# Batch and step numbering of the pipelined driver, and the semaphores that report the small weight and bias loads and the output stores

A Trainium2 kernel in raw Bass, reviewed for correctness before it was run.

## The reference

~~~python
import numpy as np
import jax
import jax.numpy as jnp
def _softmax(x, axis=-1):
    return jax.nn.softmax(x, axis=axis)
def _gelu(x):
    return jax.nn.gelu(x, approximate=True)
def _silu(x):
    return jax.nn.silu(x)
def _sigmoid(x):
    return jax.nn.sigmoid(x)
def _layernorm(x, axis=-1, eps=1e-05):
    m = jnp.mean(x, axis=axis, keepdims=True)
    v = jnp.var(x, axis=axis, keepdims=True)
    return (x - m) / jnp.sqrt(v + eps)
def _scatter_add(tgt, idx, src, axis=0):
    return tgt.at[idx].add(src)
def _segment_sum(src, seg, n):
    return jax.ops.segment_sum(src, seg, n)
kernel_name = 'mk_recurrent_d1_jaxref_r4_34a3f0'
def setup_inputs(seed: int=0):
    np.random.seed(seed)
    _w = jnp.asarray
    def _L0_attn_setup():
        import jax, jax.numpy as jnp
        import numpy as np
        EPS = 1e-06
        def _l2_norm(t):
            inv = 1.0 / jnp.linalg.norm(t, ord=2, axis=-2)
            return t * inv[:, None, :]
        key = jax.random.key(seed)
        ks = jax.random.split(key, 8)
        B, C, D = (16, 512, 256)
        s = 1.0 / np.sqrt(D)
        return {'x': jax.random.normal(ks[0], (B, C, D), dtype=jnp.float32), 'Wq': jax.random.normal(ks[1], (D, D), dtype=jnp.float32) * s, 'bq': jnp.zeros((D,), dtype=jnp.float32), 'Wk': jax.random.normal(ks[2], (D, D), dtype=jnp.float32) * s, 'bk': jnp.zeros((D,), dtype=jnp.float32), 'Wv': jax.random.normal(ks[3], (D, D), dtype=jnp.float32) * s, 'bv': jnp.zeros((D,), dtype=jnp.float32), 'gamma': jax.random.normal(ks[4], (1,), dtype=jnp.float32) * 0.1}
    _L0_attn_in = _L0_attn_setup()
    def _L0_ffn_setup():
        import jax, jax.numpy as jnp
        import numpy as np
        BLOCK = 16
        _GRID = jnp.array([0.0, 0.5, 1.0, 1.5, 2.0, 3.0, 4.0, 6.0], dtype=jnp.float32)
        _MID = jnp.array([0.25, 0.75, 1.25, 1.75, 2.5, 3.5, 5.0], dtype=jnp.float32)
        def fp4_quant_dequant(x):
            shape = x.shape
            xb = x.reshape(shape[:-1] + (shape[-1] // BLOCK, BLOCK))
            scale = jnp.max(jnp.abs(xb), axis=-1, keepdims=True) / 6.0
            scale = jnp.maximum(scale, jnp.float32(1e-12))
            xn = xb / scale
            idx = jnp.searchsorted(_MID, jnp.abs(xn))
            q = _GRID[idx] * jnp.sign(xn) * scale
            return q.reshape(shape)
        def fp4_linear(x, w):
            xq = fp4_quant_dequant(x)
            wq = fp4_quant_dequant(w)
            return jnp.einsum('bsk,nk->bsn', xq, wq)
        key = jax.random.key(seed)
        k1, k2, k3, k4 = jax.random.split(key, 4)
        H, I = (256, 704)
        x = jax.random.normal(k1, (4, 1024, H), dtype=jnp.float32)
        w_gate = jax.random.normal(k2, (I, H), dtype=jnp.float32) * 0.02
        w_up = jax.random.normal(k3, (I, H), dtype=jnp.float32) * 0.02
        w_down = jax.random.normal(k4, (H, I), dtype=jnp.float32) * 0.02
        return {'x': x, 'w_gate': w_gate, 'w_up': w_up, 'w_down': w_down}
    _L0_ffn_in = _L0_ffn_setup()
    _d = {'L0_attn_x': _L0_attn_in['x'], 'L0_attn_Wq': _L0_attn_in['Wq'], 'L0_attn_bq': _L0_attn_in['bq'], 'L0_attn_Wk': _L0_attn_in['Wk'], 'L0_attn_bk': _L0_attn_in['bk'], 'L0_attn_Wv': _L0_attn_in['Wv'], 'L0_attn_bv': _L0_attn_in['bv'], 'L0_attn_gamma': _L0_attn_in['gamma'], 'L0_ffn_w_gate': _L0_ffn_in['w_gate'], 'L0_ffn_w_up': _L0_ffn_in['w_up'], 'L0_ffn_w_down': _L0_ffn_in['w_down']}
    _x0 = _d['L0_attn_x']
    _d['L0_attn_x'] = jax.random.normal(jax.random.fold_in(jax.random.key(seed), 1), (4, 2048, 256), dtype=_x0.dtype)
    del _x0
    return _d
def reference(L0_attn_x, L0_attn_Wq, L0_attn_bq, L0_attn_Wk, L0_attn_bk, L0_attn_Wv, L0_attn_bv, L0_attn_gamma, L0_ffn_w_gate, L0_ffn_w_up, L0_ffn_w_down):
    def _L0_attn_ref(x, Wq, bq, Wk, bk, Wv, bv, gamma):
        import jax, jax.numpy as jnp
        import numpy as np
        EPS = 1e-06
        def _l2_norm(t):
            inv = 1.0 / jnp.linalg.norm(t, ord=2, axis=-2)
            return t * inv[:, None, :]
        B, C, L = x.shape
        Q = x @ Wq.T + bq
        K = x @ Wk.T + bk
        V = x @ Wv.T + bv
        Q = jnp.transpose(_l2_norm(Q), (0, 2, 1))
        K = _l2_norm(K)
        tailor_sum = 1.0 / (L + jnp.einsum('bnc,bc->bn', Q, jnp.sum(K, axis=-1) + EPS))
        value_sum = jnp.sum(V, axis=-1)[:, :, None]
        matrix = jnp.einsum('bmn,bcn->bmc', K, V)
        matrix_sum = value_sum + jnp.einsum('bnm,bmc->bcn', Q, matrix)
        weight_value = matrix_sum * tailor_sum[:, None, :]
        return x + gamma * weight_value
    def _L0_ffn_ref(x, w_gate, w_up, w_down):
        import jax, jax.numpy as jnp
        import numpy as np
        BLOCK = 16
        _GRID = jnp.array([0.0, 0.5, 1.0, 1.5, 2.0, 3.0, 4.0, 6.0], dtype=jnp.float32)
        _MID = jnp.array([0.25, 0.75, 1.25, 1.75, 2.5, 3.5, 5.0], dtype=jnp.float32)
        def fp4_quant_dequant(x):
            shape = x.shape
            xb = x.reshape(shape[:-1] + (shape[-1] // BLOCK, BLOCK))
            scale = jnp.max(jnp.abs(xb), axis=-1, keepdims=True) / 6.0
            scale = jnp.maximum(scale, jnp.float32(1e-12))
            xn = xb / scale
            idx = jnp.searchsorted(_MID, jnp.abs(xn))
            q = _GRID[idx] * jnp.sign(xn) * scale
            return q.reshape(shape)
        def fp4_linear(x, w):
            xq = fp4_quant_dequant(x)
            wq = fp4_quant_dequant(w)
            return jnp.einsum('bsk,nk->bsn', xq, wq)
        gate = fp4_linear(x, w_gate)
        y = fp4_linear(x, w_up)
        h = jax.nn.silu(gate) * y
        return fp4_linear(h, w_down)
    x = L0_attn_x
    xn = _layernorm(x, axis=-1)
    s = _L0_attn_ref(xn, L0_attn_Wq, L0_attn_bq, L0_attn_Wk, L0_attn_bk, L0_attn_Wv, L0_attn_bv, L0_attn_gamma)
    g = _silu(_L0_ffn_ref(xn, L0_ffn_w_gate, L0_ffn_w_up, L0_ffn_w_down))
    x = x + s * g
    return x
_drawn_inputs = setup_inputs
def setup_inputs(seed=0):
    import zlib
    import numpy as np
    out = dict(_drawn_inputs(seed))
    spreads = {'L0_attn_bq': (0.0, 0.8), 'L0_attn_bk': (0.0, 0.8), 'L0_attn_bv': (0.0, 0.8)}
    factors = {'L0_attn_Wq': 8.0,
     'L0_attn_Wk': 8.0,
     'L0_attn_Wv': 8.0,
     'L0_ffn_w_gate': 3.967,
     'L0_ffn_w_up': 3.855,
     'L0_ffn_w_down': 3.838}
    for name, (base, spread) in spreads.items():
        noise = np.random.default_rng([zlib.crc32(name.encode()), seed]).standard_normal(out[name].shape)
        drawn = base * np.exp(spread * noise) if base else spread * noise
        out[name] = jnp.asarray(drawn.astype(out[name].dtype))
    for name, factor in factors.items():
        out[name] = (out[name] * factor).astype(out[name].dtype)
    return out
~~~

## The kernel before

This version passed the check below.

Parts that the change does not touch are left out, as marked.

~~~python
from contextlib import ExitStack
import concourse.bass as bass
from concourse import mybir
from concourse.alu_op_type import AluOpType as ALU
ACT = mybir.ActivationFunctionType
AX = mybir.AxisListType
F32 = mybir.dt.float32
F16 = mybir.dt.float16
BF16 = mybir.dt.bfloat16
P = 128
D = 256
I = 704
BATCHES = 4
TOKENS = 2048
ROWS = BATCHES * TOKENS
PAIRS = ROWS // (2 * P)
PB = TOKENS // (2 * P)
BLK = 16
XB = D // BLK
HB = I // BLK
CH = I // 2
CB = CH // BLK
KD = D // P
NCH = 2 * I // P
LOCH = NCH // 2
GUR = 2 * I // P
R0 = (GUR + 1) // 2
RING = 12
TRING = 14
GRING = 10
ENDS = PB - 2
LEADA, LEADB, LEADN, LEADT, LAGH, LAGE = 3, 2, 2, 1, 2, PB + 3
EPS_LN = 1e-5
EPS_SUM = 1e-6
TIE = 1.0 + 2.0 ** -22
BIG = 2.0 ** 22
CUT = 1.5 * BIG
XSCALE = 256.0
WTOP = 1024.0
HTOP = 256.0
MTOP = 1024.0
def build(nc, x, Wq, bq, Wk, bk, Wv, bv, gamma, w_gate, w_up, w_down, out):
    xf = x.rearrange("b c d -> (b c) d").rearrange("(u p j) d -> u p (j d)", p=P, j=2)
    of = out.rearrange("b c d -> (b c) d").rearrange("(u p j) d -> u p (j d)", p=P, j=2)
    with ExitStack() as ctx:
        def sb(name, shape, dt=F32):
            return ctx.enter_context(nc.sbuf_tensor(name, shape, dt))
        def ps(name, shape, dt=F32):
            return ctx.enter_context(nc.psum_tensor(name, shape, dt))
        def sem(name):
            return ctx.enter_context(nc.semaphore(name))
        GU = ps("GU", [P, 2, 2, 512])
        TR = ps("TR", [P, 2, 1024], F16)
        DS = ps("DS", [P, 512])
        G = ps("G", [P, 512])
# ... lines 56 to 155 left out
        DN = I + 64
# ... lines 157 to 166 left out
        S = {n: sem(n) for n in names}
# ... lines 168 to 195 left out
        ASKS = {(-1, 1, 2): "gram0_first", (0, 0, 1): "gram0_last", (0, 1, 2): "gram1", (1, 1, 0): "turn",
                (2, 0, 0): "t1q", (2, 1, 0): "t1k", (3, 0, 0): "cols", (3, 0, 2): "norms", (3, 1, 2): "raw",
                (4, 0, 2): "tailor", (4, 1, 2): "product", (5, 1, 2): "high_low", (6, 0, 1): "row"}
        ANSWERS = {(0, 1, 0): "gram0", (1, 0, 0): "sums", (1, 0, 1): "gram1", (1, 1, 1): "turn", (2, 0, 2): "t1q",
                   (2, 1, 1): "t1k", (3, 0, 1): "cols", (3, 1, 1): "norms", (4, 0, 1): "raw", (4, 1, 0): "tailor",
                   (5, 0, 1): "product", (6, 0, 0): "high_low", (6, 0, 1): "row"}
        ASKS_END = {(-1, 1, 2): "gram0_first", (0, 0, 0): "gram0_last", (0, 1, 0): "gram1", (1, 0, 1): "turn",
                    (1, 1, 1): "t1q", (2, 0, 0): "t1k", (2, 0, 2): "cols", (2, 1, 1): "norms", (3, 0, 0): "raw",
                    (3, 0, 2): "tailor", (3, 1, 1): "product", (5, 1, 2): "high_low_row"}
        ANSWERS_END = {(0, 0, 2): "gram0", (0, 1, 2): "gram1", (1, 0, 0): "sums", (1, 1, 0): "turn", (1, 1, 2): "t1q",
                       (2, 0, 1): "t1k", (2, 1, 0): "cols", (2, 1, 2): "norms", (3, 0, 1): "raw", (3, 1, 0): "tailor",
                       (3, 1, 2): "product", (5, 1, 2): "high_low_row"}
        def at_step(table, table_end, b, at):
            return (table_end if isinstance(b, int) and b == BATCHES - 1 else table).get(at)
        def own_value(eng, value, low, high):
            r = eng.alloc_register()
            eng.reg_add(r, value, 0)
            return eng.snap(r, min_val=low, max_val=high)
        def drive(eng, iteration):
            for p in range(-LEADT, PB + 4):
                iteration(p, p % 2, 0, p - PB + 3)
            with eng.Fori(1, BATCHES - 1) as b:
                for i in range(4, PB + 4):
                    iteration(b * PB + i, i % 2, b, i - PB + 3)
            for p in range(3 * PB + 4, PAIRS + 1):
                iteration(p, p % 2, BATCHES - 1, p - 4 * PB + 3)
            for p in range(PAIRS + 1, PAIRS + LAGE + 1):
                iteration(p, p % 2, BATCHES - 1, p - 4 * PB + 3, tail=True, h_at=p if p == PAIRS + 1 else None)
        def active(p, tail, h_at):
            if tail:
                on = dict.fromkeys(("xf", "xa", "xb", "xn", "xt", "m", "mb"), False)
                return on | dict(h=h_at is not None, e=p - LAGE < PAIRS, o=True)
            if isinstance(p, int):
                has = lambda u: 0 <= u < PAIRS
                return dict(xf=has(p + LEADA + 1), xa=has(p + LEADA), xb=has(p + LEADB), xn=has(p + LEADN), xt=has(p + LEADT), m=has(p), mb=has(p - 1),
                            h=has(p - LAGH), e=has(p - LAGE), o=has(p - LAGE - 1))
            return dict.fromkeys(("xf", "xa", "xb", "xn", "xt", "m", "mb", "h", "e", "o"), True)
        def at_end(p):
            return isinstance(p, int) and p - LAGE - 1 >= PAIRS - ENDS
        def end_row(p):
            return xend[p - (LAGE + 1) - (PAIRS - ENDS)]
        def pending(p):
            before = active(p - 1, False, None)
            return before["e"] and before["m"]
        def s_bank(k, j, m_on):
            return DS[:, D:2 * D] if m_on else GU[:, j, k, 0:D]
# ... lines 242 to 273 left out
        def _(sp):
            wr = wraw.rearrange("p (r d) -> p r d", d=D)
            def load_x(u, k):
                wait(sp, "xs_done", u - 1)
                sp.dma_start(xin[:, k].rearrange("p j d -> p (j d)"), rows(xf, u)).then_inc(S[f"x_in{k}"], 16)
            load_x(0, 0)
            sp.dma_start(wr[:, 0:5, :], w_gate[0:640].rearrange("(r p) d -> p r d", p=P)).then_inc(S["w_in0"], 16)
            sp.dma_start(wr[0:64, 5, :], w_gate[640:704]).then_inc(S["w_in0"], 16)
            sp.dma_start(wr[64:128, 5, :], w_up[0:64]).then_inc(S["w_in0"], 16)
            sp.dma_start(wr[:, 6:11, :], w_up[64:704].rearrange("(r p) d -> p r d", p=P)).then_inc(S["w_in1"], 16)
            load_x(1, 1)
            sp.dma_start(draw.rearrange("p (n i) -> p n i", n=2),
                         w_down.rearrange("(n p) i -> p n i", p=P)).then_inc(S["w_in2"], 16)
            sp.dma_start(wqkv[:, 0], Wq.rearrange("(k p) d -> p k d", p=P)).then_inc(S["small_w"], 16)
            sp.dma_start(wqkv[:, 1], Wk.rearrange("(k p) d -> p k d", p=P)).then_inc(S["small_w"], 16)
            sp.dma_start(wvx[:, :, 0:D], Wv.rearrange("(k p) d -> p k d", p=P)).then_inc(S["small_w"], 16)
            sp.dma_start(brow[:, 0], bq.rearrange("(o d) -> o d", o=1)).then_inc(S["small_w"], 16)
            sp.dma_start(brow[:, 1], bk.rearrange("(o d) -> o d", o=1)).then_inc(S["small_w"], 16)
            sp.dma_start(bbc[:, 0], bq.rearrange("(o d) -> o d", o=1).broadcast_to([P, D])).then_inc(S["small_w"], 16)
            sp.dma_start(bbc[:, 1], bk.rearrange("(o d) -> o d", o=1).broadcast_to([P, D])).then_inc(S["small_w"], 16)
            sp.dma_start(gam[:, :], gamma.rearrange("(o d) -> o d", o=1).broadcast_to([P, 1])).then_inc(S["small_w"], 16)
            for k in range(KD):
                sp.dma_start(bcol[:, k:k + 1], bq[k * P:(k + 1) * P].rearrange("(p o) -> p o", o=1)).then_inc(S["small_w"], 16)
                sp.dma_start(bcol[:, 2 + k:3 + k], bk[k * P:(k + 1) * P].rearrange("(p o) -> p o", o=1)).then_inc(S["small_w"], 16)
                sp.dma_start(wvx[:, k, D:D + 1], bv[k * P:(k + 1) * P].rearrange("(p o) -> p o", o=1)).then_inc(S["small_w"], 16)
            load_x(2, 0)
            def iteration(p, k, b=0, i=-1, tail=False, h_at=None):
                on = active(p, tail, h_at)
                if on["xf"]:
                    load_x(p + LEADA + 1, (k + LEADA + 1) % 2)
                if isinstance(p, int) and p == PAIRS - 1:
                    for name, value in (("xs_done", PAIRS), ("xlo", PAIRS), ("xt_d", PAIRS), ("xg_d", PAIRS)):
                        sp.wait_ge(S[name], value)
                    for z in range(ENDS):
                        sp.dma_start(xend[z], rows(xf, PAIRS - ENDS + z)).then_inc(S["xend_in"], 16)
                if on["e"] and not (isinstance(p, int) and p - LAGE >= PAIRS - ENDS):
                    ke = (k + LAGE) % 2
                    sp.dma_start(xe[:, ke], rows(xf, p - LAGE)).then_inc(S[f"xe_in{ke}"], 16)
                if on["o"]:
                    e = p - LAGE - 1
                    wait(sp, "o_d", e + 1)
                    ko = (k + LAGE + 1) % 2
                    sp.dma_start(rows(of, e), end_row(p) if at_end(p) else o[:, ko]).then_inc(S[f"out_d{ko}"], 16)
            drive(sp, iteration)
            sp.wait_ge(S["out_d0"], 8 * PAIRS)
            sp.wait_ge(S["out_d1"], 8 * PAIRS)
        @block.gpsimd
        def _(pool):
            g = nc.gpsimd
            g.memset(id16[:, :], 0.0).then_inc(S["consts"], 1)
            g.memset(id32[:, :], 0.0).then_inc(S["consts"], 1)
            g.memset(half[:, :], -0.5).then_inc(S["consts"], 1)
            pool.wait_ge(S["consts"], 3)
            g.affine_select(out=id16[:, :], in_=id16[:, :], compare_op=ALU.not_equal, fill=1.0, base=0,
                            pattern=[[-1, P]], channel_multiplier=1).then_inc(S["consts"], 1)
            g.affine_select(out=id32[:, :], in_=id32[:, :], compare_op=ALU.not_equal, fill=1.0, base=0,
                            pattern=[[-1, P]], channel_multiplier=1).then_inc(S["consts"], 1)
            pool.wait_ge(S["ones"], 1)
            def w_divide(z):
                src, _, blks = w_units()[z]
                pool.wait_ge(S["wrrd"], z + 1)
                if z == 2:
                    pool.wait_ge(S["wgd"], 1)
                g.tensor_tensor(paired_in_order(w_t[z][:, 0:blks * BLK]), in_order(src),
                                spread_in_order(wrr[:, 96 * z:96 * z + blks], blks), ALU.mult).then_inc(S["wtd"], 1)
            def x_rstd(p):
                u = p + LEADA
                wait(pool, "var_e", u + 1)
                wait(pool, "xs_done", u)
                g.tensor_tensor(rs[:, :], ve[:, :], half[:, 0:2], ALU.pow).then_inc(S["rstd"], 1)
                wait(pool, "rstd", u + 1)
                wait(pool, "var_m", u + 1)
                g.tensor_tensor(x_shift[:, :], nm[:, :], rs[:, :], ALU.mult).then_inc(S["nb_d"], 1)
            def x_low(p, k):
                u, q = p + LEADA, (k + LEADA) % 2
                wait(pool, "xhi", u + 1)
                slot = ring(xnat, u, RING)
                g.tensor_tensor(slot[:, :, D:2 * D], xs[:, q], slot[:, :, 0:D], ALU.subtract).then_inc(S["xlo"], 1)
            def x_divide(p, k):
                u, q = p + LEADA, (k + LEADA) % 2
                wait(pool, "xrr_d", u + 1)
                wait(pool, "xg_d", u)
                g.tensor_tensor(paired_in_order(xt[:, :]), in_order(xs[:, q].rearrange("p j d -> p (j d)")),
                                spread_in_order(xrr[:, :], 2 * XB), ALU.mult).then_inc(S["xt_d"], 1)
# ... lines 358 to 360 left out
            w_divide(1)
            pool.wait_ge(S["wmaxd"], 2)
            g.partition_all_reduce(wall[:, :], wmax[:, :], P, bass.bass_isa.ReduceOp.max).then_inc(S["walld"], 1)
            x_divide(-3, 1)
            x_rstd(-2)
# ... lines 366 to 369 left out
            def norm_products(b):
                for z, (t1, wT) in enumerate(((t1q, wqT), (t1k, wkT))):
                    wait(pool, "t1_ev", 2 * b + 2)
                    g.tensor_tensor(prod[:, z], t1[:, :, :], wT[:, :, :], ALU.mult).then_inc(S["prod1"], 1)
                    wait(pool, "prod1", 2 * b + z + 1)
                    g.tensor_tensor(prod[:, z, 0], prod[:, z, 0], prod[:, z, 1], ALU.add).then_inc(S["prod_d"], 1)
            def iteration(p, k, b=0, i=-1, tail=False, h_at=None):
                on = active(p, tail, h_at)
                if i == 3:
                    wait(pool, "gram_d", 2 * b + 2)
                if on["mb"]:
                    u, q = p - 1, (k + 1) % 2
                    wait(pool, "hrr_d", u + 1)
                    wait(pool, "hg_d", u)
                    g.tensor_tensor(paired(ht[:, 0:2 * I]), paired(h[:, q]), spread(hrr[:, q], 4 * CB),
                                    ALU.mult).then_inc(S["ht_d"], 1)
                last_batch = isinstance(b, int) and b == BATCHES - 1
                if on["xa"]:
                    x_low(p, k)
                    x_divide(p, k)
                if on["o"]:
                    e, ko = p - LAGE - 1, (k + LAGE + 1) % 2
                    wait(pool, "y_d", 2 * e + 2)
                    if at_end(p):
                        pool.wait_ge(S["xend_in"], 16 * ENDS)
                        g.tensor_tensor(end_row(p), y[:, ko], end_row(p), ALU.add).then_inc(S["o_d"], 1)
                    else:
                        wait(pool, f"xe_in{ko}", 8 * (e - ko) + 16)
                        wait(pool, f"out_d{ko}", 8 * (e - ko))
                        g.tensor_tensor(o[:, ko], y[:, ko], xe[:, ko], ALU.add).then_inc(S["o_d"], 1)
                if on["xf"]:
                    x_rstd(p + 1)
                if i == 2:
                    norm_products(b)
                if i == (2 if last_batch else 3):
                    wait(pool, "nrm2", b + 1)
                    g.tensor_tensor(inv[:, :], nrm[:, :], half[:, :], ALU.pow).then_inc(S["inv_d"], 1)
                if i == (3 if last_batch else 5):
                    wait_apart(pool, "mtop_d", b + 1)
                    g.partition_all_reduce(mall[:, :], mtop[:, :], P, bass.bass_isa.ReduceOp.max).then_inc(S["mall_d"], 1)
            drive(pool, iteration)
        @block.scalar
        def _(act):
            a = nc.scalar
            def w_abs(z):
                _, _, blks = w_units()[z]
                act.wait_ge(S["wtd"], z + 1)
# ... lines 417 to 504 left out
            def down_out(p, j):
                for i, (n, c0, nc_) in down_slots(p, j):
                    act.wait_ge(S["w_tr"], GUR + i + 1)
                    a.copy(wdT[:, c0:c0 + nc_, n * P:(n + 1) * P],
                           TR[:, (i + j) % 2, 0:nc_ * P].rearrange("p (c m) -> p c m", m=P)).then_inc(S["w_ev"], 1)
            def iteration(p, k, b=0, i=-1, tail=False, h_at=None):
                on = active(p, tail, h_at)
                h_p = p if h_at is None else h_at
# ... lines 513 to 547 left out
        def _(dve):
# ... lines 549 to 565 left out
            def x_var(p, part):
# ... lines 567 to 570 left out
                if part == 1:
                    wait(dve, "aggr", 2 * u + 2)
                    wait(dve, "nb_d", u)
                    v.tensor_scalar(nm[:, :], mv[:, :, 0], -1.0, None, ALU.mult).then_inc(S["var_m"], 1)
                    v.tensor_scalar(ve[:, :], mv[:, :, 1], EPS_LN, 1.0 / XSCALE ** 2, ALU.add, ALU.mult).then_inc(S["var_e"], 1)
            def x_scales(p, k, part):
                u, q = p + LEADA, (k + LEADA) % 2
                if part == 0:
                    wait(dve, "xs_done", u + 1)
                    v.tensor_reduce(xam[:, :], xs[:, q].rearrange("p j (b k) -> p (j b) k", b=XB), AX.X, ALU.max, apply_absolute_value=True).then_inc(S["xamax"], 1)
                if part == 1:
                    wait(dve, "xamax", u + 1)
                    v.tensor_scalar(xss[:, q], xam[:, :], TIE / 6.0, 1e-12 * XSCALE, ALU.mult, ALU.max).then_inc(S["xss_d"], 1)
                if part == 2:
                    wait(dve, "xss_d", u + 1)
                    wait(dve, "xt_d", u)
                    v.reciprocal(xrr[:, :], xss[:, q]).then_inc(S["xrr_d"], 1)
                    v.tensor_scalar(xs1[:, q], xss[:, q], -1.0, None, ALU.mult).then_inc(S["xs1_d"], 1)
                if part == 3:
                    wait(dve, "xs1_d", u + 1)
                    v.scalar_tensor_tensor(xs2[:, q], xss[:, q], -1.0, xs1[:, q], ALU.mult, ALU.subtract).then_inc(S["xs2_d"], 1)
            def x_round(p, k, part):
                u, q = p + LEADB, (k + LEADB) % 2
                if part == 0:
                    wait(dve, "xT_d", u + 1)
                    v.scalar_tensor_tensor(xt[:, :], xT[:, :], CUT, xt[:, :], ALU.max, ALU.add).then_inc(S["xw_d"], 1)
                if part == 1:
                    wait(dve, "xw_d", u + 1)
                    v.scalar_tensor_tensor(xg[:, :], xT[:, :], CUT, xt[:, :], ALU.max, ALU.subtract).then_inc(S["xg_d"], 1)
                if part == 2:
                    wait(dve, "xg_d", u + 1)
# ... lines 602 to 613 left out
            def h_scales(p, k, part):
                u, q = p, k
                if part == 0:
                    wait(dve, "h_d", 4 * u + 4)
                    v.tensor_reduce(per_block(ham[:, :]), paired_in_order(h[:, q]), AX.X, ALU.max,
                                    apply_absolute_value=True).then_inc(S["ham_d"], 1)
                if part == 1:
                    wait(dve, "ham_d", u + 1)
                    v.tensor_scalar(hss[:, :], ham[:, :], TIE / 6.0, 1e-12, ALU.mult, ALU.max).then_inc(S["hss_d"], 1)
                if part == 2:
                    wait(dve, "hss_d", u + 1)
                    v.reciprocal(hrr[:, q], hss[:, :]).then_inc(S["hrr_d"], 1)
            def h_parts(p, k, part):
                u, q = p - 1, (k + 1) % 2
                if part == 0:
                    v.tensor_reduce(hmx[:, :], hss[:, :].rearrange("p (j b) -> p j b", j=2), AX.X, ALU.max).then_inc(S["hmx_d"], 1)
                if part == 1:
                    wait(dve, "hmx_d", u + 1)
                    v.reciprocal(hbe[:, :], hmx[:, :]).then_inc(S["hbe_d"], 1)
                    wait(dve, "g_d", 2 * (u - 1))
                    v.tensor_scalar(hun[:, q], hmx[:, :], wkap[:, 1:2], None, ALU.mult).then_inc(S["hun_d"], 1)
                if part == 2:
                    wait(dve, "hbe_d", u + 1)
                    v.tensor_tensor(hsp[:, :].rearrange("p (j b) -> p j b", j=2), hss[:, :].rearrange("p (j b) -> p j b", j=2),
                                    hbe[:, :].rearrange("p (j o) -> p j o", o=1).broadcast_to([P, 2, HB]), ALU.mult).then_inc(S["hsp_d"], 1)
                if part == 3:
                    wait(dve, "hsp_d", u + 1)
                    v.tensor_scalar(hs1[:, q], hsp[:, :], -HTOP, None, ALU.mult).then_inc(S["hs1_d"], 1)
                if part == 4:
                    wait(dve, "hs1_d", u + 1)
                    v.scalar_tensor_tensor(hs2[:, q], hsp[:, :], -HTOP, hs1[:, q], ALU.mult, ALU.subtract).then_inc(S["hs2_d"], 1)
            def h_round(p, k, part):
                u, q = p - 1, (k + 1) % 2
                if part == 0:
                    wait(dve, "hT_d", u + 1)
                    v.scalar_tensor_tensor(ht[:, 0:2 * I], hT[:, 0:2 * I], CUT, ht[:, 0:2 * I], ALU.max, ALU.add).then_inc(S["hw_d"], 1)
                if part == 1:
                    wait(dve, "hw_d", u + 1)
                    v.scalar_tensor_tensor(hg[:, 0:2 * I], hT[:, 0:2 * I], CUT, ht[:, 0:2 * I], ALU.max, ALU.subtract).then_inc(S["hg_d"], 1)
                if part >= 2:
                    j = part - 2
# ... lines 655 to 669 left out
            def answer(b, step):
                down = 1.0 / XSCALE ** 2
                if step in ("gram0", "gram1"):
                    m = int(step == "gram1")
                    wait(dve, "gram_d", 2 * b + m + 1)
                    v.tensor_scalar(HLs[:, m], G[:, D:2 * D], down, None, ALU.mult).then_inc(S["gram_e1"], 1)
                    wait(dve, "gram_e1", 2 * b + m + 1)
                    if m:
# ... lines 678 to 680 left out
                if step == "sums":
                    wait(dve, "x_ev", 2 * ((b + 1) * PB - 1))
                    v.tensor_reduce(ssum[:, :], xsum[:, :, :], AX.X, ALU.add).then_inc(S["sum_rd"], 1)
                    wait(dve, "sum_rd", b + 1)
                    v.tensor_scalar(scol[:, :], ssum[:, :], 1.0 / XSCALE, None, ALU.mult).then_inc(S["sum_ev"], 1)
                if step == "turn":
                    wait(dve, "lh_tr", b + 1)
# ... lines 688 to 713 left out
                if step == "tailor":
# ... lines 715 to 722 left out
                    wait(dve, "den2", b + 1)
                    v.tensor_scalar(den[:, :], den[:, :], float(D), None, ALU.add).then_inc(S["den3"], 1)
                    wait(dve, "den3", b + 1)
                    v.reciprocal(den[:, :], den[:, :]).then_inc(S["den4"], 1)
                    wait(dve, "den4", b + 1)
                    v.tensor_scalar(gt[:, :], den[:, :], gam[:, 0:1], None, ALU.mult).then_inc(S["gt_d"], 1)
                    wait(dve, "gt_d", b + 1)
                    v.tensor_tensor(gi[:, :], gt[:, :], inv[:, 0:2], ALU.mult).then_inc(S["gi_d"], 1)
                    v.tensor_scalar(rt[:, :], gt[:, :], wvs[:, D:D + 1], None, ALU.mult).then_inc(S["rt_d"], 1)
                    for i in range(2):
                        v.scalar_tensor_tensor(mt[:, i, i * P:(i + 1) * P], wvs[:, i * P:(i + 1) * P], gt[:, i:i + 1], id32[:, :],
# ... lines 734 to 737 left out
                if step == "product":
# ... lines 739 to 747 left out
                    wait(dve, "mt_d", 4 * b + 4)
                    v.tensor_reduce(mtop[:, :], mt[:, :, :], AX.XY, ALU.max, apply_absolute_value=True).then_inc(S["mtop_d"], 1)
                if step in ("high_low", "high_low_row"):
                    wait(dve, "mall_d", b + 1)
                    v.tensor_scalar(unm[:, :], mall[:, :], 1.0 / (MTOP * XSCALE), None, ALU.mult).then_inc(S["kap1"], 1)
                    v.reciprocal(kap[:, :], mall[:, :]).then_inc(S["kap1"], 1)
                    wait(dve, "kap1", 2 * b + 2)
                    v.tensor_scalar(kap[:, :], kap[:, :], MTOP, None, ALU.mult).then_inc(S["kap_d"], 1)
                    wait(dve, "kap_d", b + 1)
                    wait(dve, "m_tr", b + 1)
                    gm = G[:, :].rearrange("p (k n) -> p k n", k=KD)
                    v.tensor_scalar(Mx[:, 0], gm, kap[:, 0:1], None, ALU.mult).then_inc(S["mhi_d"], 1)
                    wait(dve, "mhi_d", b + 1)
                    v.scalar_tensor_tensor(Mx[:, 1], gm, kap[:, 0:1], Mx[:, 0], ALU.mult, ALU.subtract).then_inc(S["mats"], 1)
                if step in ("row", "high_low_row"):
                    wait(dve, "r_tr", b + 1)
                    v.tensor_scalar(Rx[0:1, :], G[0:1, 0:D], kap[0:1, 0:1], None, ALU.mult).then_inc(S["rhi_d"], 1)
                    wait(dve, "rhi_d", b + 1)
                    v.scalar_tensor_tensor(Rx[32:33, :], G[0:1, 0:D], kap[0:1, 0:1], Rx[0:1, :], ALU.mult,
                                           ALU.subtract).then_inc(S["mats"], 1)
            def w_scales(z):
                src, _, blks = w_units()[z]
                own = slice(96 * z, 96 * z + blks)
                dve.wait_ge(S[f"w_in{z}"], 48 if z == 0 else 16)
                v.tensor_reduce(wam[:, own], src.rearrange("p (b k) -> p b k", k=BLK),
                                AX.X, ALU.max, apply_absolute_value=True).then_inc(S["wamax"], 1)
                dve.wait_ge(S["wamax"], z + 1)
                v.tensor_scalar(wss[:, own], wam[:, own], TIE / 6.0, 1e-12, ALU.mult, ALU.max).then_inc(S["wssd"], 1)
                dve.wait_ge(S["wssd"], z + 1)
                v.reciprocal(wrr[:, own], wss[:, own]).then_inc(S["wrrd"], 1)
            def w_largest():
                for m, own in enumerate((slice(0, GUR * XB), slice(192, 192 + 4 * CB))):
                    v.tensor_reduce(wmax[:, m:m + 1], wam[:, own], AX.X, ALU.max).then_inc(S["wmaxd"], 1)
            def w_parts():
                dve.wait_ge(S["walld"], 1)
                v.tensor_scalar(wbeta[:, :], wall[:, :], 6e-12, 1.0 / WTOP, ALU.max, ALU.mult).then_inc(S["wbet"], 1)
                dve.wait_ge(S["wbet"], 1)
                v.tensor_scalar(wkap[:, 0:1], wbeta[:, 0:1], 1.0 / (XSCALE * TIE * TIE), None, ALU.mult).then_inc(S["wkapd"], 1)
                v.tensor_scalar(wkap[:, 1:2], wbeta[:, 1:2], 1.0 / (HTOP * TIE * TIE), None, ALU.mult).then_inc(S["bpre"], 1)
                v.reciprocal(wall[:, :], wbeta[:, :]).then_inc(S["wbet"], 1)
                dve.wait_ge(S["wbet"], 2)
# ... lines 789 to 796 left out
            def w_round(z):
                _, _, blks = w_units()[z]
                n = blks * BLK
                dve.wait_ge(S["wTd"], z + 1)
                v.scalar_tensor_tensor(w_t[z][:, 0:n], w_T[z][:, 0:n], CUT, w_t[z][:, 0:n], ALU.max, ALU.add).then_inc(S["wwd"], 1)
                dve.wait_ge(S["wwd"], z + 1)
                if z == 2:
                    dve.wait_ge(S["wlod"], 1)
                v.scalar_tensor_tensor(w_g[z][:, 0:n], w_T[z][:, 0:n], CUT, w_t[z][:, 0:n], ALU.max, ALU.subtract).then_inc(S["wgd"], 1)
            def gate_up_out(r):
                dve.wait_ge(S["w_tr"], r + 1)
# ... lines 808 to 813 left out
                dve.wait_ge(S["ws2d"], z + 1)
                for part, scales, done in ((0, ws1, "whid"), (1, ws2, "wlod")):
                    v.tensor_tensor(dst[part], paired(w_g[z][:, 0:blks * BLK]),
                                    spread(scales[:, 96 * z:96 * z + blks], blks), ALU.mult).then_inc(S[done], 1)
            x_front(-3, 1)
            dve.wait_ge(S["stats"], 2)
            for part in range(2):
                x_var(-3, part)
            w_scales(0)
            w_scales(1)
            for part in range(4):
                x_scales(-3, 1, part)
            w_scales(2)
            w_largest()
            x_front(-2, 0)
            dve.wait_ge(S["stats"], 4)
            for part in range(2):
                x_var(-2, part)
            dve.wait_ge(S["small_w"], 16 * (8 + 3 * KD))
            v.tensor_scalar(bcolc[:, :], bcol[:, :], float(TOKENS), None, ALU.mult).then_inc(S["bpre"], 1)
            v.tensor_scalar(cbq[:, :], brow[:, 0], float(TOKENS), None, ALU.mult).then_inc(S["bpre"], 1)
            w_round(0)
            w_round(1)
            w_parts()
            w_scaled(0)
            w_scaled(1)
            gate_up_out(1)
            for part in range(4):
                x_scales(-2, 0, part)
            gate_up_out(3)
            for part in range(3):
                x_round(-2, 0, part)
            gate_up_out(5)
            x_front(-1, 1)
            dve.wait_ge(S["stats"], 6)
            for part in range(2):
                x_var(-1, part)
# ... lines 851 to 857 left out
            dve.wait_ge(S["bpre"], 8)
            def iteration(p, k, b=0, i=-1, tail=False, h_at=None):
                on = active(p, tail, h_at)
                def attention(j, c):
                    step = at_step(ANSWERS, ANSWERS_END, b, (i, j, c))
                    if step in ("high_low", "high_low_row"):
                        wait(dve, "y_d", 2 * b * PB)
                    if step:
                        answer(b, step)
# ... lines 867 to 921 left out
                    h_mul(p, k, 1, 1)
                attention(1, 1)
                if on["mb"]:
                    h_round(p, k, 3)
                if on["m"]:
                    h_scales(p, k, 0)
                if on["e"] and not on["m"]:
                    e_mul(p, k, 1, False)
                attention(1, 2)
                if on["m"]:
                    h_scales(p, k, 1)
                    h_scales(p, k, 2)
            drive(dve, iteration)
        @block.tensor
        def _(pe):
            t = nc.tensor
            pe.wait_ge(S["consts"], 5)
            pe.wait_ge(S["ones"], 2)
            pe.wait_ge(S["small_w"], 16 * (8 + 3 * KD))
            pe.wait_ge(S["bpre"], 3)
            for i in range(2):
                if i:
                    pe.wait_ge(S["a_ev"], i)
                for k in range(KD):
                    for n in range(KD):
                        last = t.transpose(G[:, k * D + n * P:k * D + (n + 1) * P], wqkv[:, i, n, k * P:(k + 1) * P], id32[:, :])
                last.then_inc(S["a_tr"], 1)
            pe.wait_ge(S["a_ev"], 2)
            for m in range(KD):
                last = t.matmul(G[:, 0:D + 2], ones32[:, :], wvx[:, m], start=(m == 0), stop=(m == KD - 1))
            last.then_inc(S["wvs_mm"], 1)
            for r in range(GUR):
                pe.wait_ge(S["whid"], 1 if r < R0 else 2)
                pe.wait_ge(S["wlod"], 1 if r < R0 else 2)
                if r >= 2:
                    pe.wait_ge(S["wd_ev" if r % 2 else "w_ev"], r // 2)
                for q in range(2):
                    for c in range(KD):
# ... lines 960 to 977 left out
            def hidden_transposes(p, k, j, c, x_on):
# ... lines 979 to 1001 left out
                for z in (range(6) if c == 0 else range(6, NCH)):
                    zz = z if c == 0 else z - 6
                    last = t.transpose(TR[:, bank, zz * P:(zz + 1) * P], hq[:, q, j, z * P:(z + 1) * P], id16[:, :])
                last.then_inc(S["hA_tr" if c == 0 else "hB_tr"], 1)
            def row_transposes(p, k, j, h_on, n_on):
                u, q = p + LEADT, (k + LEADT) % 2
# ... lines 1008 to 1043 left out
            def down_product(p, k, j, m_on):
# ... lines 1045 to 1047 left out
                wait(pe, "g_d", n)
                wait(pe, "y_d", 2 * (min(p, PAIRS) if isinstance(p, int) else p) - 2 * LAGE + (j if m_on else 0))
                for z in range(NCH):
                    t.matmul(DS[:, 0:D], hqT[:, j, z], wdT[:, z], start=(z == 0), stop=False)
                for z in range(LOCH + 1):
                    last = t.matmul(DS[:, 0:D], hqT[:, j, LOCH + z], wdT[:, NCH + z], start=False, stop=(z == LOCH))
                last.then_inc(S["down_d"], 1)
            def s_product(p, k, j, b, first, m_on):
                e = p - LAGE
                n = 2 * e + j
                bank = s_bank(k, j, m_on)
                if m_on:
                    wait(pe, "g_d", 2 * (p - LAGH) + j + 1)
                elif p == PAIRS:
                    pe.wait_ge(S["h_d"], 4 * PAIRS)
                else:
                    wait(pe, "y_d", n - 3)
                if first:
                    wait(pe, "mats", 2 * b + 2)
                slot = ring(xnT, e, TRING)
                for i, (a_, b_) in enumerate(((1, 0), (0, 0), (0, 1))):
                    for kc in range(KD):
                        t.matmul(bank, slot[:, j, 2 * a_ + kc], Mx[:, b_, kc], start=(i == 0 and kc == 0), stop=False)
                t.matmul(bank, lift[:, :], Rx[:, :], start=False, stop=True).then_inc(S["s_d"], 1)
            def tile(first, n):
                return ring(xnat, first + n // 2, RING)[:, n % 2]
            def ask(b, step):
                tiles = TOKENS // P
                if step in ("gram0_first", "gram0_last", "gram1"):
                    first = b * PB if isinstance(b, int) else own_value(pe, b * PB, PB, (BATCHES - 2) * PB)
                    m = int(step == "gram1")
                    n0, n1 = {"gram0_first": (0, PB), "gram0_last": (PB, tiles), "gram1": (0, tiles)}[step]
                    wait(pe, "xlo", b * PB + n1 // 2)
                    wait(pe, "xhi", b * PB + n1 // 2)
                    wait(pe, *(("gram_e2", 2 * b + 1) if m else ("mats", 2 * b)))
                    for n in range(n0, n1):
                        x_ = tile(first, n)
                        last = t.matmul(G[:, m * P:2 * D], x_[:, m * P:(m + 1) * P], x_[:, m * P:2 * D],
                                        start=(n == 0), stop=(n == tiles - 1))
                    if n1 == tiles:
                        last.then_inc(S["gram_d"], 1)
                if step == "turn":
                    wait(pe, "gram_e2", 2 * b + 2)
                    for k in range(KD):
                        for c in range(KD):
                            from_ = As if (k, c) == (1, 0) else HLs
                            last = t.transpose(G[:, k * D + c * P:k * D + (c + 1) * P], from_[:, c, k * P:(k + 1) * P], id32[:, :])
                    last.then_inc(S["lh_tr"], 1)
# ... lines 1096 to 1152 left out
                if step in ("row", "high_low_row"):
# ... lines 1154 to 1156 left out
                    last.then_inc(S["r_tr"], 1)
            def iteration(p, k, b=0, i=-1, tail=False, h_at=None):
                on = active(p, tail, h_at)
                h_p = p if h_at is None else h_at
# ... lines 1161 to 1191 left out
_INS = ["L0_attn_x", "L0_attn_Wq", "L0_attn_bq", "L0_attn_Wk", "L0_attn_bk", "L0_attn_Wv", "L0_attn_bv",
        "L0_attn_gamma", "L0_ffn_w_gate", "L0_ffn_w_up", "L0_ffn_w_down"]
_OUT = (4, 2048, 256)
def kernel(**inputs):
# ... lines 1196 to 1200 left out
    for name in _INS:
        a = _np.ascontiguousarray(inputs[name])
        arrays[f"in_{name}"] = a
        args.append(nc.dram_tensor(f"in_{name}", a.shape, mybir.dt.from_np(a.dtype), kind="ExternalInput").ap())
    out = nc.dram_tensor("out_0", _OUT, F32, kind="ExternalOutput").ap()
# ... lines 1206 to 1209 left out
~~~

## The change

One helper, `batch_step`, now derives the batch and attention step of every pipeline trip, so the prologue, dynamic loop, last batch and tail share one rule instead of four hand-written formulas. The two broadcast bias loads into `bbc` report on `out_d0` and `out_d1`, which are idle until the first output store. This leaves twelve loads on `small_w`, so PE's own wait there no longer counts the broadcasts. Waits on the three semaphores are rebased to the new counts, and the declared range of the Gram tile base is widened to reach the last batch.

~~~diff
--- before.py
+++ after.py
@@ -210,18 +210,22 @@
         def own_value(eng, value, low, high):
             r = eng.alloc_register()
             eng.reg_add(r, value, 0)
             return eng.snap(r, min_val=low, max_val=high)
+        def batch_step(p):
+            b = max(0, min(BATCHES - 1, (p - 4) // PB))
+            return b, p - (b + 1) * PB + 3
         def drive(eng, iteration):
             for p in range(-LEADT, PB + 4):
-                iteration(p, p % 2, 0, p - PB + 3)
+                iteration(p, p % 2, *batch_step(p))
             with eng.Fori(1, BATCHES - 1) as b:
                 for i in range(4, PB + 4):
-                    iteration(b * PB + i, i % 2, b, i - PB + 3)
-            for p in range(3 * PB + 4, PAIRS + 1):
-                iteration(p, p % 2, BATCHES - 1, p - 4 * PB + 3)
+                    later, step = batch_step(i)
+                    iteration(b * PB + i, i % 2, b + later, step)
+            for p in range((BATCHES - 1) * PB + 4, PAIRS + 1):
+                iteration(p, p % 2, *batch_step(p))
             for p in range(PAIRS + 1, PAIRS + LAGE + 1):
-                iteration(p, p % 2, BATCHES - 1, p - 4 * PB + 3, tail=True, h_at=p if p == PAIRS + 1 else None)
+                iteration(p, p % 2, *batch_step(p), tail=True, h_at=p if p == PAIRS + 1 else None)
         def active(p, tail, h_at):
             if tail:
                 on = dict.fromkeys(("xf", "xa", "xb", "xn", "xt", "m", "mb"), False)
                 return on | dict(h=h_at is not None, e=p - LAGE < PAIRS, o=True)
@@ -288,10 +292,10 @@
             sp.dma_start(wqkv[:, 1], Wk.rearrange("(k p) d -> p k d", p=P)).then_inc(S["small_w"], 16)
             sp.dma_start(wvx[:, :, 0:D], Wv.rearrange("(k p) d -> p k d", p=P)).then_inc(S["small_w"], 16)
             sp.dma_start(brow[:, 0], bq.rearrange("(o d) -> o d", o=1)).then_inc(S["small_w"], 16)
             sp.dma_start(brow[:, 1], bk.rearrange("(o d) -> o d", o=1)).then_inc(S["small_w"], 16)
-            sp.dma_start(bbc[:, 0], bq.rearrange("(o d) -> o d", o=1).broadcast_to([P, D])).then_inc(S["small_w"], 16)
-            sp.dma_start(bbc[:, 1], bk.rearrange("(o d) -> o d", o=1).broadcast_to([P, D])).then_inc(S["small_w"], 16)
+            sp.dma_start(bbc[:, 0], bq.rearrange("(o d) -> o d", o=1).broadcast_to([P, D])).then_inc(S["out_d0"], 16)
+            sp.dma_start(bbc[:, 1], bk.rearrange("(o d) -> o d", o=1).broadcast_to([P, D])).then_inc(S["out_d1"], 16)
             sp.dma_start(gam[:, :], gamma.rearrange("(o d) -> o d", o=1).broadcast_to([P, 1])).then_inc(S["small_w"], 16)
             for k in range(KD):
                 sp.dma_start(bcol[:, k:k + 1], bq[k * P:(k + 1) * P].rearrange("(p o) -> p o", o=1)).then_inc(S["small_w"], 16)
                 sp.dma_start(bcol[:, 2 + k:3 + k], bk[k * P:(k + 1) * P].rearrange("(p o) -> p o", o=1)).then_inc(S["small_w"], 16)
@@ -314,10 +318,10 @@
                     wait(sp, "o_d", e + 1)
                     ko = (k + LAGE + 1) % 2
                     sp.dma_start(rows(of, e), end_row(p) if at_end(p) else o[:, ko]).then_inc(S[f"out_d{ko}"], 16)
             drive(sp, iteration)
-            sp.wait_ge(S["out_d0"], 8 * PAIRS)
-            sp.wait_ge(S["out_d1"], 8 * PAIRS)
+            sp.wait_ge(S["out_d0"], 8 * PAIRS + 16)
+            sp.wait_ge(S["out_d1"], 8 * PAIRS + 16)
         @block.gpsimd
         def _(pool):
             g = nc.gpsimd
             g.memset(id16[:, :], 0.0).then_inc(S["consts"], 1)
@@ -394,9 +398,9 @@
                         pool.wait_ge(S["xend_in"], 16 * ENDS)
                         g.tensor_tensor(end_row(p), y[:, ko], end_row(p), ALU.add).then_inc(S["o_d"], 1)
                     else:
                         wait(pool, f"xe_in{ko}", 8 * (e - ko) + 16)
-                        wait(pool, f"out_d{ko}", 8 * (e - ko))
+                        wait(pool, f"out_d{ko}", 8 * (e - ko) + 16)
                         g.tensor_tensor(o[:, ko], y[:, ko], xe[:, ko], ALU.add).then_inc(S["o_d"], 1)
                 if on["xf"]:
                     x_rstd(p + 1)
                 if i == 2:
@@ -828,9 +832,11 @@
             x_front(-2, 0)
             dve.wait_ge(S["stats"], 4)
             for part in range(2):
                 x_var(-2, part)
-            dve.wait_ge(S["small_w"], 16 * (8 + 3 * KD))
+            dve.wait_ge(S["small_w"], 16 * (6 + 3 * KD))
+            dve.wait_ge(S["out_d0"], 16)
+            dve.wait_ge(S["out_d1"], 16)
             v.tensor_scalar(bcolc[:, :], bcol[:, :], float(TOKENS), None, ALU.mult).then_inc(S["bpre"], 1)
             v.tensor_scalar(cbq[:, :], brow[:, 0], float(TOKENS), None, ALU.mult).then_inc(S["bpre"], 1)
             w_round(0)
             w_round(1)
@@ -936,9 +942,9 @@
         def _(pe):
             t = nc.tensor
             pe.wait_ge(S["consts"], 5)
             pe.wait_ge(S["ones"], 2)
-            pe.wait_ge(S["small_w"], 16 * (8 + 3 * KD))
+            pe.wait_ge(S["small_w"], 16 * (6 + 3 * KD))
             pe.wait_ge(S["bpre"], 3)
             for i in range(2):
                 if i:
                     pe.wait_ge(S["a_ev"], i)
@@ -1073,9 +1079,9 @@
                 return ring(xnat, first + n // 2, RING)[:, n % 2]
             def ask(b, step):
                 tiles = TOKENS // P
                 if step in ("gram0_first", "gram0_last", "gram1"):
-                    first = b * PB if isinstance(b, int) else own_value(pe, b * PB, PB, (BATCHES - 2) * PB)
+                    first = b * PB if isinstance(b, int) else own_value(pe, b * PB, PB, (BATCHES - 1) * PB)
                     m = int(step == "gram1")
                     n0, n1 = {"gram0_first": (0, PB), "gram0_last": (PB, tiles), "gram1": (0, tiles)}[step]
                     wait(pe, "xlo", b * PB + n1 // 2)
                     wait(pe, "xhi", b * PB + n1 // 2)
~~~

## The check

The check is the build for the chip, then a run in the instruction-level simulator with its race detector on. The run must end, and the outputs must be finite and agree with the reference within bounds. The ways it can end:

A. it passes
B. a data race: two accesses to the same memory (SBUF, PSUM or DRAM) that nothing orders, a PSUM bank conflict among them
C. a semaphore race: a wait that different increments can meet, or an increment or clear that is not ordered with a wait and can change what the wait sees
D. deadlock or hang: instructions wait on each other for ever, whether the build finds the cycle, the simulator stops, or the run times out
E. NaN or inf turns up in an output or on the way
F. wrong values: finite, but they differ from the reference by more than the check allows
G. a read of memory that was never written or still holds another tile's data, or an access out of bounds
H. the build refuses the kernel: no space, an operand or instruction that the hardware rules do not allow, or a check of the builder such as low-precision accumulation
I. the chip stops the program with an error

## The review, before the run

**Constants.** PB = 8, PAIRS = 32, LAGE = 11, KD = 2, ENDS = 6, BATCHES = 4.

**Driver numbering.**
- Prologue, p = -1..11: `(p - 4) // PB` is -1 or 0, clamped to b = 0. The step is p - 5, as before.
- Loop, i = 4..11: `later` is 0 and the step is i - 5. The pair index is still `b * PB + i`.
- Last batch, p = 28..32: 24//8 to 28//8 is 3, and the step is p - 29, the old `p - 4 * PB + 3`.
- Tail, p = 33..43: p - 4 reaches 39, quotient 4, clamped to 3, step p - 29.

Every trip gets the same arguments, so the `ASKS` and `ANSWERS` lookups do not move. In the loop, `b + later` remains a runtime value, so `isinstance(b, int)` still picks the ordinary tables. Adding an int to `b` is already done (`wait(dve, "sum_rd", b + 1)`), and so is multiplying such a sum (`(b + 1) * PB - 1`).

**`own_value` range.** The real values are 8 and 16, inside the new [8, 24]. `first + n // 2` may now be taken to reach 31. Other users of `ring(xnat, …, RING)` already reach 30 (p = 27 plus LEADA). Both lie in the same turn of the 12-slot ring, so the wider bound is loose but harmless.

**`small_w`.** The remaining increments are Wq, Wk, Wv, two `brow` loads, `gam` and 3·KD = 6 column loads. That is 12 loads, or 192. Both visible waits ask `16 * (6 + 3 * KD)` = 192, the full total, so no partial count from loads in flight can satisfy them. An old 224 left in an elided section would hang. The PE and DVE waits shown are both rebased.

**`bbc` visibility.** DVE waits for `out_d0` and `out_d1` at 16 before it computes `bcolc` and `cbq` and raises `bpre` for them. DVE waits for both broadcasts itself, so its reads of `bbc` after those waits stay ordered. SP issues both broadcasts before `load_x(2, 0)`, the first load that can block, so the new DVE waits cannot form a cycle.

**`out_d0` and `out_d1`, the place that deserves the least trust.** Two kinds of DMA share each semaphore. The Trainium skill's DMA page warns that two DMAs in flight on one semaphore can fill each other's partial counts. The broadcast and the first store therefore must not overlap.

They do not. Store 0 needs `o_d` ≥ 1, which Pool raises after `y_d` ≥ 2. That `y` needs the S product, which waits for `mats` from DVE, and DVE has by then passed both `out_d` waits. Only the broadcast can meet DVE's threshold of 16.

**Reuse of `o`.** `ko` equals e % 2, since LAGE + 1 = 12 is even. Before writing pair e, Pool waits `8 * (e - ko) + 16`: 16 for the broadcast plus 16 for each earlier store of that parity.
- e = 0 and e = 1 wait 16, already reached.
- e = 2 waits 32, meaning store 0 has landed.
- e = 25 waits 208, the broadcast plus 12 stores.

At most one store of that parity is outstanding at each wait, as before. A missing offset would have left this wait one store short; it is present.

**End of run.** Pairs 26..31 are stored from separate `xend` rows and skip this wait. Each parity carries 16 stores, 256, plus 16. SP's final waits ask `8 * PAIRS + 16` = 272, the exact total, so no store is still in flight when the kernel ends.

**Numerics, shapes, PSUM.** No arithmetic, operand, bank or buffer changes. The DMA bodies are identical apart from the semaphore two of them signal.

The residual risk is an elided wait on `small_w` or `out_d` that was not rebased, or a builder objection to the new expression.

A 91%, B 1%, C 3%, D 2%, E 0%, F 1%, G 0%, H 2%, I 0%

Forecast: A.

## The result

The version passed the check. It also gave the right result on a Trainium2 chip.

## An earlier try

An earlier version of this change deadlocked:

~~~text
DeadlockException: Deadlock detected!
simulate(): machine quiescent with 22 timeline(s) still parked — deadlock:
  core 0 I-10637: parked on DeviceAcquire { device: Engine { engine: PE, component: WAIT_STAGE }, role: OTHER, parts: DeviceParts { mask: 65535, mode: 0 } }
  core 0 I-10637: parked on SemWait { wait: SyncWait { sync_type: semaphore, id: 189, ant_name: Some("gram_e2"), wait_mode: sem_ge_imm, wait_value: Some(8), wait_reg: None }, receive_overhead_ns: 29 }
  core 0 I-10638: parked on DeviceAcquire { device: Engine { engine: PE, component: WAIT_STAGE }, role: OTHER, parts: DeviceParts { mask: 65535, mode: 0 } }
  core 0 I-10639: parked on DeviceAcquire { device: Engine { engine: PE, component: WAIT_STAGE }, role: OTHER, parts: DeviceParts { mask: 65535, mode: 0 } }
  core 0 I-10640: parked on DeviceAcquire { device: Engine { engine: PE, component: WAIT_STAGE }, role: OTHER, parts: DeviceParts { mask: 65535, mode: 0 } }
  core 0 I-10642: parked on DeviceAcquire { device: Engine { engine: PE, component: WAIT_STAGE }, role: OTHER, parts: DeviceParts { mask: 65535, mode: 0 } }
[cut]
~~~

From that version to this one:

~~~diff
--- before.py
+++ after.py
@@ -193,22 +193,23 @@
             return ap.rearrange("p (n o e) -> p n o e", o=1, e=2).broadcast_to([P, blks // 2, BLK, 2])
         def spread_in_order(ap, blks):
             return ap.rearrange("p (n e o) -> p n e o", o=1, e=2).broadcast_to([P, blks // 2, 2, BLK])
         ASKS = {(-1, 1, 2): "gram0_first", (0, 0, 1): "gram0_last", (0, 1, 2): "gram1", (1, 1, 0): "turn",
                 (2, 0, 0): "t1q", (2, 1, 0): "t1k", (3, 0, 0): "cols", (3, 0, 2): "norms", (3, 1, 2): "raw",
                 (4, 0, 2): "tailor", (4, 1, 2): "product", (5, 1, 2): "high_low", (6, 0, 1): "row"}
         ANSWERS = {(0, 1, 0): "gram0", (1, 0, 0): "sums", (1, 0, 1): "gram1", (1, 1, 1): "turn", (2, 0, 2): "t1q",
                    (2, 1, 1): "t1k", (3, 0, 1): "cols", (3, 1, 1): "norms", (4, 0, 1): "raw", (4, 1, 0): "tailor",
                    (5, 0, 1): "product", (6, 0, 0): "high_low", (6, 0, 1): "row"}
-        ASKS_END = {(1, 0, 2): "turn", (1, 1, 1): "t1q", (2, 0, 0): "t1k", (2, 0, 2): "cols", (2, 1, 1): "norms",
-                    (3, 0, 0): "raw", (3, 0, 2): "tailor", (3, 1, 1): "product", (5, 1, 2): "high_low_row"}
-        ANSWERS_END = {(1, 0, 0): "sums", (1, 0, 1): "gram1", (1, 1, 0): "turn", (1, 1, 2): "t1q", (2, 0, 1): "t1k",
-                       (2, 1, 0): "cols", (2, 1, 2): "norms", (3, 0, 1): "raw", (3, 1, 0): "tailor",
+        ASKS_END = {(-1, 1, 2): "gram0_first", (0, 0, 0): "gram0_last", (0, 1, 0): "gram1", (1, 0, 1): "turn",
+                    (1, 1, 1): "t1q", (2, 0, 0): "t1k", (2, 0, 2): "cols", (2, 1, 1): "norms", (3, 0, 0): "raw",
+                    (3, 0, 2): "tailor", (3, 1, 1): "product", (5, 1, 2): "high_low_row"}
+        ANSWERS_END = {(0, 0, 2): "gram0", (0, 1, 2): "gram1", (1, 0, 0): "sums", (1, 1, 0): "turn", (1, 1, 2): "t1q",
+                       (2, 0, 1): "t1k", (2, 1, 0): "cols", (2, 1, 2): "norms", (3, 0, 1): "raw", (3, 1, 0): "tailor",
                        (3, 1, 2): "product", (5, 1, 2): "high_low_row"}
         def at_step(table, table_end, b, at):
             return (table_end if isinstance(b, int) and b == BATCHES - 1 else table).get(at)
         def own_value(eng, value, low, high):
             r = eng.alloc_register()
             eng.reg_add(r, value, 0)
             return eng.snap(r, min_val=low, max_val=high)
         def batch_step(p):
             b = max(0, min(BATCHES - 1, (p - 4) // PB))
~~~

## Which parts matter

Each of these was run through the same check:

- the change without its part at lines 292 to 293 (from `sp.dma_start(bbc[:, 0], bq.rearrange("(o d) -> o d", o=1).broadcast_to`) of the kernel before: failed with a semaphore race ("SemaphoreRace: PE (I-5440) waits for semaphore $106 small_w >= 192, which can be met by SP (I-59) (incremented it to 16), SP (I-60) (incremented it to 32), SP (I-61) (incremented it to 48), SP (I-62) (incremented it to 64), SP (I-63) (incremented it to 80), SP (I-64) (incremented it to 96), SP (I-65) (incremented it to 112), SP (I-66) (incremented it to 128), SP (I-67) (incremented it to 144), SP (I-68) (incremented it to 160), SP (I-69) (incremented it to 176), SP (I-70) (incremented it to 192) and also by SP (I-61) (incremented it to 48), SP (I-62) (in")
- the change without its part at lines 318 to 319 (from `sp.wait_ge(S["out_d0"], 8 * PAIRS)`) of the kernel before: failed with a semaphore race ("SemaphoreRace: SP (I-305) waits for semaphore $161 out_d0 >= 256, which can be met by SP (I-289) (incremented it to 224), SP (I-293) (incremented it to 240), SP (I-297) (incremented it to 256) and also by SP (I-293) (incremented it to 240), SP (I-297) (incremented it to 256), SP (I-301) (incremented it to 272): on hardware the wait may pass after either.")
- the change without its part at lines 832 to 832 (from `dve.wait_ge(S["small_w"], 16 * (8 + 3 * KD))`) of the kernel before: deadlocked ("DeadlockException: Deadlock detected! / simulate(): machine quiescent with 19 timeline(s) still parked — deadlock: /   core 0 I-1036: parked on SemWait { wait: SyncWait { sync_type: semaphore, id: 172, ant_name: Some("wtd"), wait_mode: sem_ge_imm, wait_value: Some(3), wait_reg: None }, receive_overhead_ns: 4 }")

## Why

The change holds because every threshold was moved together with the increments it counts, and the new driver formula hands each trip the arguments it had before.

**Moved broadcast loads.** Each of the two `bbc` loads now adds 16 to `out_d0` or `out_d1`. That leaves twelve loads on `small_w`: Wq, Wk, Wv, two `brow` rows, `gam` and six columns, which is 192. DVE and PE wait `16 * (6 + 3 * KD)` = 192, the full total, so no subset of loads can satisfy the wait.

Two runs show the slips. With the loads left on `small_w`, fourteen loads reach 224 and "PE (I-5440) waits for semaphore $106 small_w >= 192" was reported as a semaphore race: different sets of twelve can meet it. With the DVE wait left at `16 * (8 + 3 * KD)` = 224, the run deadlocked, since only 192 arrives.

The timeline printed for that deadlock waits for `wtd` at 3. On DVE the `small_w` wait stands before `w_round(0)`, which raises `wgd`. On Pool, `w_divide(2)` waits `pool.wait_ge(S["wgd"], 1)` before its product raises `wtd`. On the scalar engine `w_abs(z)` waits `wtd` at `z + 1`. So a `w_abs(2)` waits for Pool and Pool waits for DVE; this chain is read from the code, and some of its calls are left out above.

**Broadcast and stores on one semaphore.** The Trainium skill's DMA page says that two DMAs in flight on one semaphore can fill each other's counts. Here the first store comes after `wait(sp, "o_d", e + 1)`, and `o_d` after `y_d`. The S product behind `y_d` needs `mats`, which DVE raises only after `dve.wait_ge(S["out_d0"], 16)` and its twin. The broadcast alone can meet those two waits.

**Reuse of `o`.** Pool waits `8 * (e - ko) + 16`. For e = 2 that is 32: the broadcast plus store 0. Under the old formula 16 would suffice and the broadcast alone would meet it, so that this wait would not cover store 0 (not run).

**Last stores.** Pairs 26 to 31 leave from `xend` without that wait, so four stores of one parity may be in flight, the last one that did wait (pair 24 or 25) among them. On `out_d0`, pair 24 counts to 224, then 26, 28 and 30 to 240, 256 and 272. The old final wait at 256 was run and failed: "out_d0 >= 256" could be met with or without the increment to 272. The new 272 is the total.

**Numbering and tables.** Batch 3's steps -1, 0 and 1 fall in static trips 28, 29 and 30. There `b` is the int 3, so `at_step` reads only the `_END` tables. The earlier try had the same `batch_step`, but `ASKS_END` had no Gram step and `ANSWERS_END` no `gram0`.

PE's program then held no Gram products for batch 3 before `turn` at (1, 0, 2). DVE's `gram1` answer stood at (1, 0, 1), waiting `gram_d` at 8. `turn` waits `gram_e2` at 2·3 + 2 = 8, the value in the report. PE waited for DVE's answers, and the `gram_d` increments DVE needed existed nowhere in the program. This was a missing producer rather than a crossed order. That DVE was parked is inferred from the code, because the report is cut.

**Not settled.** No run isolates the `batch_step` rewrite, the wider `own_value` bound, Pool's offset or PE's rebased wait. By count, the first two change no value used: the trips match, and the base is 8 or 16.

## On a chip

This version also gave the right result on a Trainium2 chip, so what stays open is other timings of DMA completion than those seen. The Trainium skill's DMA page says a DMA's engines finish independently and only the full increment means that all data has landed. By the code, the rebased `small_w` and final `out_d` waits ask full totals, and Pool's waits ask the count of all earlier DMAs of that parity, so they should not depend on that order.

## The review in hindsight

The forecast was right. Three steps decided it: working out `batch_step` trip by trip and finding "Every trip gets the same arguments, so the `ASKS` and `ANSWERS` lookups do not move"; counting twelve loads to 192; and counting 272 per parity for the final waits.

Its remark that an old 224 "would hang" matches the run with the DVE wait left alone. Its statement that "no partial count from loads in flight can satisfy them" names what failed when the broadcasts stayed on `small_w`.

It named `out_d0` and `out_d1` as the place that deserves the least trust and closed it with the chain from `o_d` back to `mats`, plus the reuse counts for e = 0, 1, 2 and 25.

One point was thin. For the final waits it gave the exact total, and as its use that no store would be in flight at the end. It did not say that four stores of one parity may overlap there, which makes the old final threshold of 256 a semaphore race.

## What to carry to other kernels

When a DMA moves to another semaphore, recount both semaphores and every wait on them: here a threshold one or two DMAs short was a semaphore race, and a threshold two DMAs too high was a deadlock. Where several DMAs of one semaphore may be in flight, wait for the total. If a semaphore is shared by two uses, find the chain that completes the first use before the second is issued. When schedule tables are chosen by whether an index is static, check that each batch's table holds every step that batch must run, producers included.
